# A change to a kernel

A Trainium2 kernel in raw Bass. Each change is traced through the code before it is run; then its result is given, and at the end why.

## The inputs

From the reference program:

~~~python
kernel_name = 'mk_gnn_resnorm_d2_gnn_r32_6f61de'
~~~

The reference program's inputs, by name, type and shape:

~~~text
x: float32 [25000, 160]
src: int32 [25000]
dst: int32 [25000]
edge_attr_4: float32 [25000, 4]
edge_attr_64: float32 [25000, 64]
edge_attr_8: float32 [25000, 8]
node_vec1: float32 [25000, 1]
L0_gnn_W1_0: float32 [64, 64]
L0_gnn_W1_1: float32 [32, 32]
L0_gnn_Wfc1: float32 [8, 64]
L0_gnn_Wfc2: float32 [64, 64]
L0_gnn_Wfc3: float32 [64, 224]
L0_gnn_W2_0: float32 [96, 64]
L0_gnn_W2_1: float32 [128, 32]
L0_gnn_Wsc0: float32 [64, 64]
L0_gnn_Wsc1: float32 [32, 32]
L0_gnn_g0: float32 [64]
L0_gnn_g1: float32 [32]
L1_gnn_lin1_ws: float32 [64, 64]
L1_gnn_lin1_wv: float32 [32, 32]
L1_gnn_fc_w1: float32 [64, 64]
L1_gnn_fc_w2: float32 [64, 224]
L1_gnn_sc_ws: float32 [64, 96]
L1_gnn_sc_wv: float32 [32, 32]
L1_gnn_lin2_ws: float32 [96, 96]
L1_gnn_lin2_wv: float32 [128, 32]
~~~

## The kernel

This version passes the check below.

~~~python
from contextlib import ExitStack
import concourse.bass as bass
import concourse.mybir as mybir
from concourse.alu_op_type import AluOpType as ALU
ACT = mybir.ActivationFunctionType
F32 = mybir.dt.float32
I32 = mybir.dt.int32
AX_X = mybir.AxisListType.X
P = 128
TILES = 4
ROWS = P * TILES
N_NODES = 25000
GROUPS = -(-N_NODES // ROWS)
N_PAD = GROUPS * ROWS
COLS = GROUPS * TILES
TABLES = 2
S_IN, V_IN, XYZ = 64, 32, 3
V3 = V_IN * XYZ
F_IN = S_IN + V3
HID = 64
W_ALL = 2 * S_IN + 3 * V_IN
OUT_S = (64, 96)
ATTR = (8, 64)
SLOT = 256
BANK = 512
EPS = 1e-5
NEIGHBOURS = 16.0
HIDDEN_SCALE = (ATTR[0] ** -0.5, ATTR[1] ** -0.5)
def _columns(widths):
    at, out = 0, {}
    for name, n in widths:
        out[name] = (at, at + n)
        at += n
    return out, at
WEIGHT_COLS, WEIGHT_WIDTH = _columns([
    ("node_s0", 64 + 64), ("node_v0", 2 * V3), ("node_s1", 96 + 64), ("node_v1", 2 * V3),
    ("fc1_0", HID), ("fc2_0", HID), ("edge_w0", W_ALL), ("fc1_1", HID), ("edge_w1", W_ALL),
    ("outA0", V_IN + 64), ("outB0", 64 + V3), ("outC0", V3),
    ("outA1", V_IN + 96), ("outB1", 96 + V3), ("outC1", V3)])
class Group:
    def __init__(self, half, parity):
        self.half, self.parity = half, parity
        self.index = 2 * half + parity
        self.static = isinstance(half, int)
        self.reuses = not (self.static and half <= 0)
        self.is_first = self.static and self.index == 0
        self.is_last = self.static and self.index == GROUPS - 1
    def at(self, offset):
        halves, parity = divmod(self.parity + offset, 2)
        g = Group(self.half + halves, parity)
        return None if g.static and not 0 <= g.index < GROUPS else g
    def done(self, layer=0):
        return layer * GROUPS + self.index + 1
    def uses(self, layer=0):
        return layer * ((GROUPS + 1 - self.parity) // 2) + self.half + 1
def walk(eng, *stages):
    def step(g):
        for offset, stage in stages:
            if g.at(offset) is not None:
                stage(g.at(offset))
    for first in range(-max(offset for offset, _ in stages), 4):
        step(Group(first // 2, first % 2))
    with eng.Fori(2, GROUPS // 2) as i:
        step(Group(i, 0))
        step(Group(i, 1))
    for last in range(GROUPS - 1, GROUPS - min(0, min(offset for offset, _ in stages))):
        step(Group(last // 2, last % 2))
def build(nc, t, out):
    ctx = ExitStack()
    with ctx:
        def sb(name, shape, dt=F32):
            return ctx.enter_context(nc.sbuf_tensor(name, shape, dt))
        def ps(name, shape):
            return ctx.enter_context(nc.psum_tensor(name, shape, F32))
        def sem(name):
            return ctx.enter_context(nc.semaphore(name))
        def sem2(name):
            return [sem(f"{name}{b}") for b in range(2)]
        def dram(name, shape):
            return nc.dram_tensor(name, shape, F32).ap()
        h_tab = [dram("h_tab0", (N_PAD, F_IN)), dram("h_tab1", (N_PAD, F_IN))]
        ACC_W = [OUT_S[0] + V3, OUT_S[1] + V3]
        acc_tab = [[dram(f"acc_tab{l}{k}", (N_PAD + P, ACC_W[l])) for k in range(TABLES)] for l in range(2)]
        x1_tab = dram("x1_tab", (N_PAD, F_IN))
        def rows(tab, g):
            r0 = g.index * ROWS
            return tab[bass.ds(r0, ROWS), :].rearrange("(p j) f -> p (j f)", j=TILES)
        W = sb("W", [P, WEIGHT_WIDTH])
        ident = sb("ident", [P, P])
        before = sb("before", [P, P])
        gain = sb("gain", [P, F_IN])
        eps = sb("eps", [P, 1])
        dump_row = sb("dump_row", [P, 1])
        zeros = sb("zeros", [P, TILES * ACC_W[1]])
        idx_i = [sb("src_i", [P, COLS], I32), sb("dst_i", [P, COLS], I32)]
        idx_f = [sb("src_f", [P, COLS]), sb("dst_f", [P, COLS])]
        repeats = sb("repeats", [P, 2, TILES])
        to_dump = sb("to_dump", [P, 2, COLS])
        sh = sb("sh", [P, COLS, 5])
        node_a = sb("node_a", [P, COLS])
        read_now = sb("read_now", [P, 2, TILES], I32)
        add_now = sb("add_now", [P, 2, TILES], I32)
        dump_part = sb("dump_part", [P, TILES])
        read_now_ready, add_now_ready, dump_part_ready = sem("read_now_ready"), sem("add_now_ready"), sem("dump_part_ready")
        zero1_out = sem("zero1_out")
        def weight(name, p0, p1):
            c0, c1 = WEIGHT_COLS[name]
            return W[p0:p1, c0:c1]
        idx_row = sb("idx_row", [P, 2, ROWS], I32)
        xs = sb("xs", [S_IN, 2, ROWS])
        xv = sb("xv", [V3, 2, ROWS])
        sc_sb = sb("sc_sb", [P, 2, TILES, ACC_W[1]])
        h_sb = sb("h_sb", [P, 2, TILES, F_IN])
        junk = sb("junk", [P, TILES, P])
        hg = sb("hg", [P, 2, TILES, F_IN])
        attr = sb("attr", [HID, 2, ROWS])
        hidden = sb("hidden", [P, ROWS])
        U = sb("U", [P, 2, TILES, 288])
        crossed = sb("crossed", [P, TILES, V3])
        prod = sb("prod", [P, TILES, 352])
        prodT = sb("prodT", [P, 3, ROWS])
        same = sb("same", [P, 2, TILES, P])
        pw_sb = sb("pw_sb", [P, TILES, V_IN])
        spread = sb("spread", [P, TILES, V3])
        msg = sb("msg", [P, TILES, ACC_W[1]])
        merged = sb("merged", [P, 2, TILES, ACC_W[1]])
        accs = sb("accs", [P, 2, TABLES, TILES * ACC_W[1]])
        xin = sb("xin", [P, 2, TILES, F_IN])
        y = sb("y", [P, 2, TILES, F_IN])
        total = sb("total", [P, 2, TILES, ACC_W[1]])
        sq = sb("sq", [P, TILES, F_IN])
        ms = sb("ms", [P, 2, 2, TILES])
        rms = sb("rms", [P, 2, 2, TILES])
        stats = sb("stats", [P, TILES, 6])
        mv = sb("mv", [P, TILES, 2])
        std = sb("std", [P, TILES])
        x1 = sb("x1", [P, 2, TILES, F_IN])
        psum = ps("psum", [P, 8 * BANK])
        consts_ready, weights_in, weights_zero, weights_ready = (
            sem("consts_ready"), sem("weights_in"), sem("weights_zero"), sem("weights_ready"))
        tables_in = sem("tables_in")
        idx_float, phase_end = sem("idx_float"), sem("phase_end")
        xT_in, idx_row_in = sem2("xT_in"), sem2("idx_row_in")
        node_mm, sc_evac, h_evac = sem("node_mm"), sem("sc_evac"), sem("h_evac")
        sc_out, h_out, zero_out = sem2("sc_out"), sem2("h_out"), sem("zero_out")
        counted, to_dump_ready = sem("counted"), sem("to_dump_ready")
        attr_in, hg_in = sem2("attr_in"), sem2("hg_in")
        h1_mm, h1_act, h2_mm, h2_act, w_mm = (sem("h1_mm"), sem("h1_act"), sem("h2_mm"), sem("h2_act"), sem("w_mm"))
        u_dot, u_ready = sem("u_dot"), sem("u_ready")
        prod_ready, prod_tr, prodT_ready = sem("prod_ready"), sem("prod_tr"), sem("prodT_ready")
        out_mm, pw_ready, s_ready, spread_ready, msg_ready = (
            sem("out_mm"), sem("pw_ready"), sem("s_ready"), sem("spread_ready"), sem("msg_ready"))
        same_ready, merge_mm = sem("same_ready"), sem("merge_mm")
        added = [sem(f"added{k}") for k in range(TABLES)]
        acc_in, x_in, x1_out = sem2("acc_in"), sem2("x_in"), sem2("x1_out")
        prod_part, merged_half = sem("prod_part"), sem("merged_half")
        sig = sb("sig", [P, TILES, OUT_S[1]])
        sq_ready, rms_ready, std_ready = sem("sq_ready"), sem("rms_ready"), sem("std_ready")
        ms_ready, var_ready, x1_ready = sem("ms_ready"), sem("var_ready"), sem("x1_ready")
        x1_tr, x1T_ready = sem("x1_tr"), sem("x1T_ready")
        total_sum, total_ready, sig_ready, gated = sem("total_sum"), sem("total_ready"), sem("sig_ready"), sem("gated")
        scaled, y_sum, bn_done, inverse_rms, inverse_std = (
            sem("scaled"), sem("y_sum"), sem("bn_done"), sem("inverse_rms"), sem("inverse_std"))
        ENGINES = 5
        def next_phase(eng, k):
            eng.drain().then_inc(phase_end, 1)
            eng.wait_ge(phase_end, ENGINES * k)
        waits_held = sem("waits_held")
        def hold(eng):
            eng.sem_inc(waits_held, 1)
        def blocks(name, p0, c0, src):
            first = WEIGHT_COLS[name][0]
            return [(W[p0 + V_IN * c:p0 + V_IN * (c + 1), first + c0 + V_IN * c:first + c0 + V_IN * (c + 1)], src)
                    for c in range(XYZ)]
        def part(name, p0, p1, c0, c1, src):
            first = WEIGHT_COLS[name][0]
            return [(W[p0:p1, first + c0:first + c1], src)]
        weight_dmas = []
        for l in range(2):
            sc, scv, lin, linv = t[f"sc_s{l}"], t[f"sc_v{l}"], t[f"lin_s{l}"], t[f"lin_v{l}"]
            os_ = OUT_S[l]
            weight_dmas += part(f"node_s{l}", 0, S_IN, 0, S_IN, lin)
            weight_dmas += part(f"node_s{l}", 0, S_IN, S_IN, S_IN + os_, sc)
            weight_dmas += blocks(f"node_v{l}", 0, 0, scv) + blocks(f"node_v{l}", 0, V3, linv)
            fc, q0 = t[f"fc_w{l}"], HID * (1 - l)
            for c0, c1, f0 in ((0, 64, 64), (64, 128, 0), (128, W_ALL, 128)):
                weight_dmas += part(f"edge_w{l}", q0, q0 + HID, c0, c1, fc[:, f0:f0 + c1 - c0])
            o_s, o_v = t[f"out_s{l}"], t[f"out_v{l}"]
            weight_dmas += part(f"outA{l}", 0, 64, 0, V_IN, o_v[0:64, :])
            weight_dmas += part(f"outA{l}", 64, 128, V_IN, V_IN + os_, o_s[0:64, :])
            weight_dmas += part(f"outB{l}", V3, P, 0, os_, o_s[64:96, :])
            weight_dmas += blocks(f"outB{l}", 0, os_, o_v[64:96, :]) + blocks(f"outC{l}", 0, 0, o_v[96:128, :])
        weight_dmas += part("fc1_0", 0, ATTR[0], 0, HID, t["fc1_0"])
        weight_dmas += part("fc2_0", 0, HID, 0, HID, t["fc2_0"])
        weight_dmas += part("fc1_1", 0, HID, 0, HID, t["fc1_1"])
        scales = []
        for l in range(2):
            def cols(name, a, b):
                c = WEIGHT_COLS[name][0]
                return (c + a, c + b)
            os_ = OUT_S[l]
            f_s = (96 * NEIGHBOURS) ** -0.5
            f_v = (128 * NEIGHBOURS) ** -0.5
            scales += [(cols(f"node_s{l}", 0, os_ + S_IN), S_IN ** -0.5), (cols(f"node_v{l}", 0, 2 * V3), V_IN ** -0.5),
                       (cols(f"edge_w{l}", 0, 160), HID ** -0.5),
                       (cols(f"edge_w{l}", 160, 192), (HID * 3) ** -0.5),
                       (cols(f"edge_w{l}", 192, 224), (HID * 2) ** -0.5),
                       (cols(f"outA{l}", 0, V_IN), f_v), (cols(f"outA{l}", V_IN, V_IN + os_), f_s),
                       (cols(f"outB{l}", 0, os_), f_s), (cols(f"outB{l}", os_, os_ + V3), f_v),
                       (cols(f"outC{l}", 0, V3), f_v)]
        def node_psum(base, j, a, b):
            return psum[:, (base + j) * BANK + a:(base + j) * BANK + b]
        def node_psum4(base, a, b):
            return psum[:, base * BANK:(base + TILES) * BANK].rearrange("p (j c) -> p j c", j=TILES)[:, :, a:b]
        H1_PS = psum[0:HID, 0:BANK]
        H2_PS = psum[HID:P, 0:BANK]
        W_PS = psum[:, BANK:3 * BANK].rearrange("p (j c) -> p j c", c=SLOT)
        T_PS = [psum[:, 3 * BANK:4 * BANK], psum[:, 4 * BANK:5 * BANK]]
        O_PS = psum[:, 5 * BANK:7 * BANK].rearrange("p (j c) -> p j c", c=SLOT)
        M_PS = psum[:, 7 * BANK:8 * BANK].rearrange("p (j c) -> p j c", c=SLOT)
        CHUNKS = ((0, 128), (128, 256), (256, 352))
        block = ctx.enter_context(nc.Block())
        @block.sync
        def _(sp):
            for k in range(2):
                sp.dma_start(idx_i[k][:], t[("src", "dst")[k] + "_cols"][:]).then_inc(tables_in, 16)
            sp.dma_start(sh[:], t["sh"].rearrange("p (c k) -> p c k", k=5)).then_inc(tables_in, 16)
            sp.dma_start(node_a[:], t["node_a"]).then_inc(tables_in, 16)
            sp.dma_start(gain[:], t["gain"].partition_broadcast(P)).then_inc(tables_in, 16)
            sp.wait_ge(weights_zero, 1)
            for dst, src in weight_dmas:
                sp.dma_start(dst, src).then_inc(weights_in, 16)
            def load_nodes(g):
                b = g.parity
                if g.reuses:
                    sp.wait_ge(node_mm, g.done() - 2)
                sp.dma_start(xs[:, b, :], t["xT"][g.index, 0:S_IN, :]).then_inc(xT_in[b], 16)
                sp.dma_start(xv[:, b, :], t["xT"][g.index, S_IN:F_IN, :]).then_inc(xT_in[b], 16)
            walk(sp, (0, load_nodes))
            next_phase(sp, 1)
            def load_edges(layer):
                k_add = ("src", "dst")[layer] + "_rows"
                def step(g):
                    b = g.parity
                    if g.reuses:
                        sp.wait_ge(h1_mm, g.done(layer) - 2)
                        sp.wait_ge(same_ready, g.done(layer) - 2)
                    sp.dma_start(attr[0:ATTR[layer], b, :], t[f"attrT{layer}"][g.index]).then_inc(attr_in[b], 16)
                    sp.dma_start(idx_row[:, b, :], t[k_add][g.index, :].partition_broadcast(P)).then_inc(attr_in[b], 16)
                    if layer == 0:
                        for k in range(1, TABLES):
                            sp.dma_start(rows(acc_tab[1][k], g), zeros[:, 0:TILES * ACC_W[1]]).then_inc(zero1_out, 16)
                walk(sp, (0, step))
            def load_sums(layer, x_src):
                w = ACC_W[layer]
                def step(g):
                    b = g.parity
                    if g.reuses:
                        sp.wait_ge(total_sum, g.done(layer) - 2)
                        sp.wait_ge(y_sum, g.done(layer) - 2)
                    for k in range(TABLES):
                        sp.dma_start(accs[:, b, k, 0:TILES * w], rows(acc_tab[layer][k], g)).then_inc(acc_in[b], 16)
                    sp.dma_start(xin[:, b, :, :].rearrange("p j f -> p (j f)"), rows(x_src, g)).then_inc(x_in[b], 16)
                walk(sp, (0, step))
            load_edges(0)
            sp.wait_ge(zero1_out, 16 * GROUPS * (TABLES - 1))
            next_phase(sp, 2)
            load_sums(0, t["x"])
            next_phase(sp, 3)
            load_edges(1)
            next_phase(sp, 4)
            load_sums(1, x1_tab)
            next_phase(sp, 5)
        @block.gpsimd
        def _(pool):
            pool.memset(W[:], 0.0).then_inc(weights_zero, 1)
            pool.memset(ident[:], 0.0).then_inc(consts_ready, 1)
            pool.memset(before[:], 1.0).then_inc(consts_ready, 1)
            pool.memset(eps[:], EPS).then_inc(consts_ready, 1)
            pool.memset(zeros[:], 0.0).then_inc(consts_ready, 1)
            pool.iota(dump_row[:], pattern=[[0, 1]], base=N_PAD, channel_multiplier=1,
                      allow_small_or_imprecise_dtypes=True).then_inc(consts_ready, 1)
            pool.wait_ge(consts_ready, 5)
            pool.affine_select(out=ident[:], in_=ident[:], compare_op=ALU.not_equal, fill=1.0, base=0,
                               pattern=[[-1, P]], channel_multiplier=1).then_inc(consts_ready, 1)
            pool.affine_select(out=before[:], in_=before[:], compare_op=ALU.is_gt, fill=0.0, base=0,
                               pattern=[[-1, P]], channel_multiplier=1).then_inc(consts_ready, 1)
            next_phase(pool, 1)
            def edges(layer):
                gather_by = idx_i[1 - layer]
                w = ACC_W[layer]
                def indices(g):
                    b = g.parity
                    if g.reuses:
                        pool.wait_ge(prod_ready, g.done(layer) - 2)
                        pool.wait_ge(u_ready, g.done(layer) - 2)
                    pool.tensor_copy(read_now[:, b, :], gather_by[:, bass.ds(g.index * TILES, TILES)]) \
                        .then_inc(read_now_ready, 1)
                    pool.wait_ge(read_now_ready, g.done(layer))
                    hold(pool)
                def gather(g, tiles):
                    b = g.parity
                    for j in tiles:
                        pool.indirect_dma_start(
                            out=hg[:, b, j, :], out_offset=None, in_=h_tab[layer][:, :],
                            in_offset=bass.IndirectOffsetOnAxis(ap=read_now[:, b, j:j + 1], axis=0)) \
                            .then_inc(hg_in[b], 16)
                def scatter(g, q):
                    b = g.parity
                    pool.wait_ge(add_now_ready, g.done(layer))
                    pool.wait_ge(merged_half, 2 * (g.done(layer) - 1) + q + 1)
                    hold(pool)
                    for j in range(2 * q, 2 * q + 2):
                        k = j % TABLES
                        before_this = layer * COLS // TABLES + g.index * (TILES // TABLES) + j // TABLES
                        if not g.static or before_this:
                            pool.wait_ge(added[k], 16 * before_this)
                            hold(pool)
                        pool.indirect_dma_start(
                            out=acc_tab[layer][k][:, :],
                            out_offset=bass.IndirectOffsetOnAxis(ap=add_now[:, b, j:j + 1], axis=0),
                            in_=merged[:, b, j, 0:w], in_offset=None, compute_op=ALU.add).then_inc(added[k], 16)
                walk(pool, (1, indices), (1, lambda g: gather(g, (0, 1))), (-2, lambda g: scatter(g, 0)),
                     (1, lambda g: gather(g, (2, 3))), (-2, lambda g: scatter(g, 1)))
                for k in range(TABLES):
                    pool.wait_ge(added[k], 16 * (layer + 1) * COLS // TABLES)
            def totals(layer):
                w = ACC_W[layer]
                def step(g):
                    b, n = g.parity, g.done(layer)
                    pool.wait_ge(acc_in[b], 16 * TABLES * g.uses(layer))
                    if g.reuses:
                        if layer == 0:
                            pool.wait_ge(sq_ready, n - 2)
                            pool.wait_ge(x1_ready, n - 2)
                        else:
                            pool.wait_ge(gated, g.done() - 2)
                    tot = total[:, b].rearrange("p j f -> p (j f)")[:, 0:TILES * w]
                    pool.tensor_tensor(tot, accs[:, b, 0, 0:TILES * w], accs[:, b, 1, 0:TILES * w], ALU.add) \
                        .then_inc(total_sum, 1)
                    pool.wait_ge(total_sum, n)
                    tot = tot.rearrange("p (j f) -> p j f", j=TILES)
                    if layer == 0:
                        factor = gain[:].unsqueeze(1).broadcast_to([P, TILES, w])
                    else:
                        factor = node_a[:, bass.ds(g.index * TILES, TILES)].unsqueeze(2).broadcast_to([P, TILES, w])
                    pool.tensor_tensor(y[:, b] if layer == 0 else tot, tot, factor, ALU.mult).then_inc(total_ready, 1)
                walk(pool, (0, step))
            edges(0)
            next_phase(pool, 2)
            totals(0)
            next_phase(pool, 3)
            edges(1)
            next_phase(pool, 4)
            totals(1)
            next_phase(pool, 5)
        @block.scalar
        def _(act):
            act.wait_ge(consts_ready, 7)
            for l in range(2):
                for k in range(TABLES):
                    act.dma_start(acc_tab[l][k][N_PAD:N_PAD + P, :], zeros[:, 0:ACC_W[l]]).then_inc(zero_out, 16)
            def project_out(layer, g, base):
                b, w = g.parity, ACC_W[layer]
                act.wait_ge(node_mm, g.done(layer))
                if g.reuses:
                    act.wait_ge(sc_out[b], 16 * (g.uses(layer) - 1))
                sc_buf = sc_sb[:, b].rearrange("p j f -> p (j f)")[:, 0:TILES * w]
                act.activation(sc_buf.rearrange("p (j f) -> p j f", j=TILES), node_psum4(base, S_IN, S_IN + w),
                               ACT.Copy).then_inc(sc_evac, 1)
                act.wait_ge(sc_evac, g.done(layer))
                act.dma_start(rows(acc_tab[layer][0], g), sc_buf).then_inc(sc_out[b], 16)
                if layer == 0:
                    for k in range(1, TABLES):
                        act.dma_start(rows(acc_tab[0][k], g), zeros[:, 0:TILES * w]).then_inc(zero_out, 16)
            def features_out(layer, g):
                b = g.parity
                act.wait_ge(h_evac, g.done(layer))
                act.dma_start(rows(h_tab[layer], g), h_sb[:, b].rearrange("p j f -> p (j f)")).then_inc(h_out[b], 16)
            def stores_landed(layer):
                for b in range(2):
                    last = (layer + 1) * ((GROUPS + 1 - b) // 2)
                    act.wait_ge(sc_out[b], 16 * last)
                    act.wait_ge(h_out[b], 16 * last)
                act.wait_ge(zero_out, 16 * (2 * TABLES + GROUPS * (TABLES - 1)))
            walk(act, (0, lambda g: project_out(0, g, TILES * g.parity)), (-1, lambda g: features_out(0, g)))
            stores_landed(0)
            next_phase(act, 1)
            def edges(layer):
                os_, w = OUT_S[layer], ACC_W[layer]
                def first_silu(g):
                    n = g.done(layer)
                    act.wait_ge(h1_mm, n)
                    act.activation(hidden[0:HID, :], H1_PS, ACT.Silu, scale=HIDDEN_SCALE[layer]).then_inc(h1_act, 1)
                def second_silu(g):
                    act.wait_ge(h2_mm, g.done(0))
                    act.activation(hidden[HID:P, :], H2_PS, ACT.Silu, scale=HID ** -0.5).then_inc(h2_act, 1)
                def turned_out(g, c):
                    n3 = 3 * (g.done(layer) - 1) + c + 1
                    n_rows = CHUNKS[c][1] - CHUNKS[c][0]
                    act.wait_ge(prod_tr, n3)
                    act.activation(prodT[0:n_rows, c, :], T_PS[c % 2][0:n_rows, :], ACT.Copy).then_inc(prodT_ready, 1)
                def merged_out(g):
                    b = g.parity
                    if g.reuses:
                        for k in range(TABLES):
                            base = layer * COLS // TABLES
                            act.wait_ge(added[k], 16 * (base + (g.index - 1) * (TILES // TABLES)))
                    for q in range(2):
                        act.wait_ge(merge_mm, 2 * (g.done(layer) - 1) + q + 1)
                        act.activation(merged[:, b, 2 * q:2 * q + 2, 0:w], M_PS[:, :, 0:w], ACT.Copy) \
                            .then_inc(merged_half, 1)
                def message_out(g):
                    n = g.done(layer)
                    act.wait_ge(out_mm, n)
                    if not g.is_first:
                        act.wait_ge(spread_ready, n - 1)
                    act.activation(pw_sb[:], O_PS[:, :, 0:V_IN], ACT.Copy).then_inc(pw_ready, 1)
                    if not g.is_first:
                        act.wait_ge(merge_mm, 2 * (n - 1))
                    act.activation(msg[:, :, 0:os_], O_PS[:, :, V_IN:V_IN + os_], ACT.Copy).then_inc(s_ready, 1)
                walk(act, (1, first_silu), (0, lambda g: turned_out(g, 0)), (0, lambda g: turned_out(g, 1)),
                     (0, lambda g: turned_out(g, 2)), *[(1, second_silu)] * (1 - layer), (-1, merged_out),
                     (0, message_out))
            edges(0)
            next_phase(act, 2)
            def squares(g):
                act.wait_ge(total_sum, g.done())
                if not g.is_first:
                    act.wait_ge(ms_ready, g.done() - 1)
                act.activation(sq[:].rearrange("p j f -> p (j f)"),
                               total[:, g.parity].rearrange("p j f -> p (j f)")[:, 0:TILES * F_IN],
                               ACT.Square).then_inc(sq_ready, 1)
            def root_mean_squares(g):
                b = g.parity
                act.wait_ge(ms_ready, g.done())
                for k, n_channels in enumerate((S_IN, V_IN)):
                    act.activation(rms[:, b, k, :], ms[:, b, k, :], ACT.Sqrt, bias=eps[:, 0:1],
                                   scale=1.0 / n_channels).then_inc(rms_ready, 1)
            def deviation(layer, g):
                act.wait_ge(var_ready, g.done(layer))
                act.activation(std[:], mv[:, :, 1], ACT.Sqrt, bias=eps[:, 0:1], scale=1.0).then_inc(std_ready, 1)
            def store_nodes(layer, g):
                act.wait_ge(x1_ready, g.done(layer))
                dst = x1_tab if layer == 0 else out
                act.dma_start(rows(dst, g), x1[:, g.parity].rearrange("p j f -> p (j f)")).then_inc(x1_out[g.parity], 16)
            def turned_nodes(g):
                act.wait_ge(x1_tr, g.done())
                act.activation(xs[:, 0, :], psum[0:S_IN, 0:BANK], ACT.Copy).then_inc(x1T_ready, 1)
                act.activation(xv[:, 0, :], psum[0:V3, BANK:2 * BANK], ACT.Copy).then_inc(x1T_ready, 1)
            walk(act, (-1, lambda g: deviation(0, g)), (1, squares), (-1, lambda g: store_nodes(0, g)),
                 (-1, turned_nodes), (1, root_mean_squares), (-1, lambda g: project_out(1, g, 2)),
                 (-2, lambda g: features_out(1, g)))
            stores_landed(1)
            for b in range(2):
                act.wait_ge(x1_out[b], 16 * ((GROUPS + 1 - b) // 2))
            next_phase(act, 3)
            edges(1)
            next_phase(act, 4)
            def gates(g):
                act.wait_ge(total_ready, g.done(1))
                if not g.is_first:
                    act.wait_ge(gated, g.done() - 1)
                act.activation(sig[:], total[:, g.parity, :, 0:OUT_S[1]], ACT.Sigmoid).then_inc(sig_ready, 1)
            walk(act, (-1, lambda g: deviation(1, g)), (1, gates), (-1, lambda g: store_nodes(1, g)))
            for b in range(2):
                act.wait_ge(x1_out[b], 16 * 2 * ((GROUPS + 1 - b) // 2))
            next_phase(act, 5)
        @block.vector
        def _(dve):
            dve.wait_ge(weights_in, 16 * len(weight_dmas))
            for (c0, c1), f in scales:
                dve.tensor_scalar(W[:, c0:c1], W[:, c0:c1], f, None, ALU.mult).then_inc(weights_ready, 1)
            dve.wait_ge(tables_in, 16 * 5)
            dve.wait_ge(consts_ready, 7)
            for k in range(2):
                dve.tensor_copy(idx_f[k][:], idx_i[k][:]).then_inc(idx_float, 1)
            dve.wait_ge(idx_float, 2)
            def node_features(g):
                b = g.parity
                dve.wait_ge(node_mm, g.done())
                if g.reuses:
                    dve.wait_ge(h_out[b], 16 * (g.uses() - 1))
                dve.wait_ge(sc_evac, g.done())
                dve.tensor_copy(h_sb[:, b, :, 0:S_IN], node_psum4(TILES * b, 0, S_IN))
                dve.tensor_copy(h_sb[:, b, :, S_IN:F_IN], node_psum4(TILES * b, S_IN + ACC_W[0], F_IN + ACC_W[0])) \
                    .then_inc(h_evac, 1)
            walk(dve, (0, node_features))
            for k in range(2):
                dve.tensor_scalar(to_dump[:, k], idx_f[k][:], -1.0, dump_row[:, 0:1], ALU.mult, ALU.add) \
                    .then_inc(to_dump_ready, 1)
            dve.wait_ge(to_dump_ready, 2)
            next_phase(dve, 1)
            def edges(layer):
                os_, w = OUT_S[layer], ACC_W[layer]
                def edge_sh(g, k, n, width):
                    v = sh[:, bass.ds(g.index * TILES, TILES), k:k + n]
                    return v.unsqueeze(3).broadcast_to([P, TILES, n, width])
                def directions(g):
                    b, n = g.parity, g.done(layer)
                    s, v = hg[:, b, :, 0:S_IN], hg[:, b, :, S_IN:F_IN].rearrange("p j (c u) -> p j c u", c=XYZ)
                    cross = U[:, b, :, 192:288].rearrange("p j (c u) -> p j c u", c=XYZ)
                    other = crossed[:].rearrange("p j (c u) -> p j c u", c=XYZ)
                    dve.wait_ge(hg_in[b], 16 * TILES * g.uses(layer))
                    dve.tensor_tensor(U[:, b, :, 0:F_IN], hg[:, b], edge_sh(g, 0, 1, F_IN)[:, :, 0, :], ALU.mult)
                    dve.tensor_tensor(cross[:, :, 0:2], v[:, :, 1:3], edge_sh(g, 3, 2, V_IN), ALU.mult)
                    dve.tensor_tensor(cross[:, :, 2:3], v[:, :, 0:1], edge_sh(g, 2, 1, V_IN), ALU.mult)
                    dve.tensor_tensor(other[:, :, 1:3], v[:, :, 0:2], edge_sh(g, 3, 2, V_IN), ALU.mult)
                    dve.tensor_tensor(other[:, :, 0:1], v[:, :, 2:3], edge_sh(g, 2, 1, V_IN), ALU.mult) \
                        .then_inc(u_dot, 1)
                    dve.wait_ge(u_dot, 4 * (n - 1) + 1)
                    dve.tensor_tensor(cross, cross, other, ALU.subtract).then_inc(u_dot, 1)
                    dve.wait_ge(u_dot, 4 * (n - 1) + 2)
                    dve.tensor_tensor(other, v, edge_sh(g, 1, 3, V_IN), ALU.mult).then_inc(u_dot, 1)
                    dve.wait_ge(u_dot, 4 * (n - 1) + 3)
                    dot = U[:, b, :, 160:192]
                    dve.tensor_tensor(dot, other[:, :, 0], other[:, :, 1], ALU.add).then_inc(u_dot, 1)
                    dve.wait_ge(u_dot, 4 * n)
                    dve.tensor_tensor(dot, dot, other[:, :, 2], ALU.add).then_inc(u_ready, 1)
                def same_rows(g):
                    b, n = g.parity, g.done(layer)
                    dve.wait_ge(attr_in[b], 32 * g.uses(layer))
                    if g.reuses:
                        dve.wait_ge(merge_mm, 2 * (n - 2))
                    own = idx_f[layer][:, bass.ds(g.index * TILES, TILES)].unsqueeze(2).broadcast_to([P, TILES, P])
                    idx_q = idx_row[:, b, :].rearrange("p (j q) -> p j q", j=TILES)
                    if layer or not g.is_first:
                        dve.wait_ge(counted, TILES * (n - 1))
                    for j in range(TILES):
                        dve.scalar_tensor_tensor(
                            out=junk[:, j, :], in0=idx_q[:, j, :],
                            scalar=idx_f[layer][:, bass.ds(g.index * TILES + j, 1)], in1=before[:], op0=ALU.is_equal,
                            op1=ALU.mult, accum_out=repeats[:, b, j:j + 1]).then_inc(counted, 1)
                    dve.tensor_tensor(same[:, b], idx_q, own, ALU.is_equal).then_inc(same_ready, 1)
                def rows_to_add(g):
                    b, n = g.parity, g.done(layer)
                    dve.wait_ge(counted, TILES * n)
                    cols = bass.ds(g.index * TILES, TILES)
                    dve.scalar_tensor_tensor(out=dump_part[:], in0=repeats[:, b, :], scalar=1.0,
                                             in1=to_dump[:, layer, cols], op0=ALU.min, op1=ALU.mult) \
                        .then_inc(dump_part_ready, 1)
                    dve.wait_ge(dump_part_ready, n)
                    if g.reuses:
                        base = layer * COLS // TABLES
                        for k in range(TABLES):
                            dve.wait_ge(added[k], 16 * (base + (g.index - 1) * (TILES // TABLES)))
                    dve.tensor_tensor(add_now[:, b, :], dump_part[:], idx_f[layer][:, cols], ALU.add) \
                        .then_inc(add_now_ready, 1)
                def products(g):
                    b, n = g.parity, g.done(layer)
                    dve.wait_ge(w_mm, n)
                    dve.wait_ge(u_ready, n)
                    dve.tensor_tensor(prod[:, :, 0:64], W_PS[:, :, 0:64], hg[:, b, :, 0:S_IN], ALU.mult)
                    dve.tensor_tensor(prod[:, :, 64:128], W_PS[:, :, 64:128], U[:, b, :, 0:64], ALU.mult) \
                        .then_inc(prod_part, 1)
                    def spread_w(c0):
                        return W_PS[:, :, c0:c0 + V_IN].unsqueeze(2).broadcast_to([P, TILES, XYZ, V_IN])
                    def xyz(ap):
                        return ap.rearrange("p j (c u) -> p j c u", c=XYZ)
                    dve.tensor_tensor(xyz(prod[:, :, 128:224]), spread_w(128), xyz(U[:, b, :, 64:160]), ALU.mult)
                    dve.tensor_tensor(prod[:, :, 224:256], W_PS[:, :, 160:192], U[:, b, :, 160:192], ALU.mult) \
                        .then_inc(prod_part, 1)
                    dve.tensor_tensor(xyz(prod[:, :, 256:352]), spread_w(192), xyz(U[:, b, :, 192:288]), ALU.mult) \
                        .then_inc(prod_ready, 1)
                def messages(g):
                    n = g.done(layer)
                    dve.wait_ge(pw_ready, n)
                    pw = pw_sb[:].unsqueeze(2).broadcast_to([P, TILES, XYZ, V_IN])
                    dve.tensor_tensor(spread[:].rearrange("p j (c u) -> p j c u", c=XYZ), pw,
                                      edge_sh(g, 1, 3, V_IN), ALU.mult).then_inc(spread_ready, 1)
                    dve.wait_ge(spread_ready, n)
                    dve.wait_ge(s_ready, n)
                    if not g.is_first:
                        dve.wait_ge(merge_mm, 2 * (n - 1))
                    dve.tensor_tensor(msg[:, :, os_:w], O_PS[:, :, V_IN + os_:V_IN + w], spread[:], ALU.add) \
                        .then_inc(msg_ready, 1)
                walk(dve, (0, products), (-1, messages), (-1, rows_to_add), (1, directions), (1, same_rows))
            edges(0)
            next_phase(dve, 2)
            def sum_squares(g):
                b = g.parity
                dve.wait_ge(sq_ready, g.done())
                dve.tensor_reduce(ms[:, b, 0, :], sq[:, :, 0:S_IN], AX_X, ALU.add)
                dve.tensor_reduce(ms[:, b, 1, :], sq[:, :, S_IN:F_IN], AX_X, ALU.add).then_inc(ms_ready, 1)
            def invert_rms(g):
                dve.wait_ge(rms_ready, 2 * g.done())
                dve.reciprocal(rms[:, g.parity], rms[:, g.parity]).then_inc(inverse_rms, 1)
            def scale_by_rms(g):
                b = g.parity
                dve.wait_ge(inverse_rms, g.done())
                dve.wait_ge(total_ready, g.done())
                for k, (a, c) in enumerate(((0, S_IN), (S_IN, F_IN))):
                    dve.tensor_tensor(y[:, b, :, a:c], y[:, b, :, a:c],
                                      rms[:, b, k, :].unsqueeze(2).broadcast_to([P, TILES, c - a]), ALU.mult) \
                        .then_inc(scaled, 1)
            def gate(g):
                b, n = g.parity, g.done(1)
                dve.wait_ge(total_ready, n)
                dve.wait_ge(sig_ready, n - GROUPS)
                dve.tensor_tensor(y[:, b, :, 0:S_IN], total[:, b, :, 0:S_IN], sig[:, :, 0:S_IN], ALU.mult)
                gates = sig[:, :, S_IN:OUT_S[1]].unsqueeze(2).broadcast_to([P, TILES, XYZ, V_IN])
                dve.tensor_tensor(y[:, b, :, S_IN:F_IN].rearrange("p j (c u) -> p j c u", c=XYZ),
                                  total[:, b, :, OUT_S[1]:ACC_W[1]].rearrange("p j (c u) -> p j c u", c=XYZ),
                                  gates, ALU.mult).then_inc(gated, 1)
            def add_and_moments(layer, g):
                b, n = g.parity, g.done(layer)
                dve.wait_ge(gated if layer else scaled, n - GROUPS if layer else 2 * n)
                dve.wait_ge(x_in[b], 16 * g.uses(layer))
                dve.tensor_tensor(y[:, b], y[:, b], xin[:, b], ALU.add).then_inc(y_sum, 1)
                dve.wait_ge(y_sum, n)
                for j in range(TILES):
                    last = dve.bn_stats(stats[:, j, :], y[:, b, j, :])
                last.then_inc(bn_done, 1)
                if layer or not g.is_first:
                    dve.wait_ge(x1_ready, n - 1)
                dve.wait_ge(bn_done, n)
                hold(dve)
                for j in range(TILES):
                    last = dve.bn_aggr(mv[:, j, :], stats[:, j, :])
                last.then_inc(var_ready, 1)
            def normalise(layer, g):
                b, n = g.parity, g.done(layer)
                dve.wait_ge(std_ready, n)
                dve.reciprocal(std[:], std[:]).then_inc(inverse_std, 1)
                dve.wait_ge(inverse_std, n)
                if layer or g.reuses:
                    dve.wait_ge(x1_out[b], 16 * (g.uses(layer) - 1))
                for j in range(TILES):
                    last = dve.tensor_scalar(x1[:, b, j, :], y[:, b, j, :], mv[:, j, 0:1], std[:, j:j + 1],
                                             ALU.subtract, ALU.mult)
                last.then_inc(x1_ready, 1)
            def features1(g):
                b = g.parity
                dve.wait_ge(node_mm, g.done(1))
                dve.wait_ge(sc_evac, g.done(1))
                dve.wait_ge(h_out[b], 16 * (g.uses(1) - 1))
                a = node_a[:, bass.ds(g.index * TILES, TILES)].unsqueeze(2)
                dve.tensor_tensor(h_sb[:, b, :, 0:S_IN], node_psum4(2, 0, S_IN),
                                  a.broadcast_to([P, TILES, S_IN]), ALU.mult)
                dve.tensor_tensor(h_sb[:, b, :, S_IN:F_IN], node_psum4(2, S_IN + ACC_W[1], F_IN + ACC_W[1]),
                                  a.broadcast_to([P, TILES, V3]), ALU.mult).then_inc(h_evac, 1)
            walk(dve, (0, invert_rms), (-1, lambda g: normalise(0, g)), (0, scale_by_rms), (1, sum_squares),
                 (0, lambda g: add_and_moments(0, g)), (-2, features1))
            next_phase(dve, 3)
            edges(1)
            next_phase(dve, 4)
            walk(dve, (-1, lambda g: normalise(1, g)), (0, gate), (0, lambda g: add_and_moments(1, g)))
            next_phase(dve, 5)
        @block.tensor
        def _(pe):
            pe.wait_ge(weights_ready, len(scales))
            def project(layer, base, b, last_sem):
                os_, w = OUT_S[layer], ACC_W[layer]
                ws, wv = weight(f"node_s{layer}", 0, S_IN), weight(f"node_v{layer}", 0, V3)
                for j in range(TILES):
                    s, v = xs[:, b, j * P:(j + 1) * P], xv[:, b, j * P:(j + 1) * P]
                    pe.matmul(node_psum(base, j, 0, S_IN + os_), s, ws, start=True, stop=True)
                    last = pe.matmul(node_psum(base, j, S_IN + os_, w + F_IN), v, wv, start=True, stop=True)
                last.then_inc(last_sem, 1)
            def nodes_in(g):
                b = g.parity
                pe.wait_ge(xT_in[b], 32 * g.uses())
                if g.reuses:
                    pe.wait_ge(sc_evac, g.done() - 2)
                    pe.wait_ge(h_evac, g.done() - 2)
                project(0, TILES * b, b, node_mm)
            walk(pe, (0, nodes_in))
            next_phase(pe, 1)
            def edges(layer):
                os_, w = OUT_S[layer], ACC_W[layer]
                k1 = ATTR[layer]
                h0 = HID * (1 - layer)
                def hidden1(g):
                    b, n = g.parity, g.done(layer)
                    pe.wait_ge(attr_in[b], 32 * g.uses(layer))
                    hold(pe)
                    pe.matmul(H1_PS, weight(f"fc1_{layer}", 0, k1), attr[0:k1, b, :], start=True, stop=True) \
                        .then_inc(h1_mm, 1)
                def hidden2(g):
                    pe.wait_ge(h1_act, g.done(0))
                    hold(pe)
                    pe.matmul(H2_PS, weight("fc2_0", 0, HID), hidden[0:HID, :], start=True, stop=True).then_inc(h2_mm, 1)
                def edge_weights(g):
                    n = g.done(layer)
                    pe.wait_ge(h1_act if layer else h2_act, n)
                    for j in range(TILES):
                        last = pe.matmul(W_PS[:, j, 0:W_ALL], hidden[h0:h0 + HID, j * P:(j + 1) * P],
                                         weight(f"edge_w{layer}", h0, h0 + HID), start=True, stop=True)
                    last.then_inc(w_mm, 1)
                def turn(g, c):
                    n = g.done(layer)
                    c0, c1 = CHUNKS[c]
                    if c == 2:
                        pe.wait_ge(prod_ready, n)
                        pe.wait_ge(prodT_ready, 3 * (n - 1) + 1)
                    else:
                        pe.wait_ge(prod_part, 2 * (n - 1) + c + 1)
                    for j in range(TILES):
                        last = pe.transpose(T_PS[c % 2][0:c1 - c0, j * P:(j + 1) * P], prod[:, j, c0:c1], ident[:])
                    last.then_inc(prod_tr, 1)
                def project_messages(g):
                    n = g.done(layer)
                    pe.wait_ge(prodT_ready, 3 * n)
                    if not g.is_first:
                        pe.wait_ge(msg_ready, n - 1)
                        pe.wait_ge(s_ready, n - 1)
                    for j in range(TILES):
                        def pT(c, n_rows):
                            return prodT[0:n_rows, c, j * P:(j + 1) * P]
                        pe.matmul(O_PS[:, j, 0:V_IN + os_], pT(0, P), weight(f"outA{layer}", 0, P),
                                  start=True, stop=False, skip_group_check=True)
                        pe.matmul(O_PS[:, j, V_IN:V_IN + w], pT(1, P), weight(f"outB{layer}", 0, P),
                                  start=False, stop=False, skip_group_check=True)
                        last = pe.matmul(O_PS[:, j, V_IN + os_:V_IN + w], pT(2, V3), weight(f"outC{layer}", 0, V3),
                                         start=False, stop=True, skip_group_check=True)
                    last.then_inc(out_mm, 1)
                def merge(g):
                    b, n = g.parity, g.done(layer)
                    pe.wait_ge(same_ready, n)
                    pe.wait_ge(msg_ready, n)
                    pe.wait_ge(s_ready, n)
                    for q in range(2):
                        if q or not g.is_first:
                            pe.wait_ge(merged_half, 2 * (n - 1) + q)
                        for r in range(2):
                            j = 2 * q + r
                            last = pe.matmul(M_PS[:, r, 0:w], same[:, b, j, :], msg[:, j, 0:w], start=True, stop=True)
                        last.then_inc(merge_mm, 1)
                walk(pe, (1, hidden1), (0, lambda g: turn(g, 0)), (0, lambda g: turn(g, 1)), (0, lambda g: turn(g, 2)),
                     *[(1, hidden2)] * (1 - layer), (-1, merge), (1, edge_weights), (0, project_messages))
            edges(0)
            next_phase(pe, 2)
            def nodes_turn(g):
                b, n = g.parity, g.done(0)
                pe.wait_ge(x1_ready, n)
                hold(pe)
                for j in range(TILES):
                    pe.transpose(psum[0:S_IN, j * P:(j + 1) * P], x1[:, b, j, 0:S_IN], ident[:])
                    last = pe.transpose(psum[0:V3, BANK + j * P:BANK + (j + 1) * P], x1[:, b, j, S_IN:F_IN], ident[:])
                last.then_inc(x1_tr, 1)
                pe.wait_ge(x1T_ready, 2 * n)
                if not g.is_first:
                    pe.wait_ge(sc_evac, g.done(1) - 1)
                    pe.wait_ge(h_evac, g.done(1) - 1)
                project(1, 2, 0, node_mm)
            walk(pe, (0, nodes_turn))
            next_phase(pe, 3)
            edges(1)
            next_phase(pe, 4)
            next_phase(pe, 5)
INS = ("x", "xT", "src_cols", "dst_cols", "src_rows", "dst_rows", "sh", "node_a", "attrT0", "attrT1", "gain",
       "sc_s0", "sc_v0", "lin_s0", "lin_v0", "fc1_0", "fc2_0", "fc_w0", "out_s0", "out_v0",
       "sc_s1", "sc_v1", "lin_s1", "lin_v1", "fc1_1", "fc_w1", "out_s1", "out_v1")
def kernel(x, src, dst, edge_attr_4, edge_attr_64, edge_attr_8, node_vec1, L0_gnn_W1_0, L0_gnn_W1_1, L0_gnn_Wfc1,
           L0_gnn_Wfc2, L0_gnn_Wfc3, L0_gnn_W2_0, L0_gnn_W2_1, L0_gnn_Wsc0, L0_gnn_Wsc1, L0_gnn_g0, L0_gnn_g1,
           L1_gnn_lin1_ws, L1_gnn_lin1_wv, L1_gnn_fc_w1, L1_gnn_fc_w2, L1_gnn_sc_ws, L1_gnn_sc_wv, L1_gnn_lin2_ws,
           L1_gnn_lin2_wv):
    import numpy as np
    import concourse.bacc as bacc
    from concourse.bass_utils import run_bass_kernel_spmd
    extra = N_PAD - N_NODES
    def padded(a, fill=0):
        return np.pad(np.asarray(a), ((0, extra),) + ((0, 0),) * (a.ndim - 1), constant_values=fill)
    def by_component(a):
        v = a[:, S_IN:].reshape(-1, V_IN, XYZ).transpose(0, 2, 1).reshape(-1, V3)
        return np.concatenate([a[:, :S_IN], v], 1)
    def columns(a):
        return a.reshape((COLS, P) + a.shape[1:]).swapaxes(0, 1).reshape(P, -1)
    xp = padded(by_component(np.asarray(x)))
    src_p, dst_p = padded(src, N_NODES), padded(dst, N_NODES)
    sh = padded(edge_attr_4)
    v = {
        "x": xp,
        "xT": xp.reshape(GROUPS, P, TILES, F_IN).transpose(0, 3, 2, 1).reshape(GROUPS, F_IN, ROWS),
        "src_cols": columns(src_p), "dst_cols": columns(dst_p),
        "src_rows": src_p.reshape(GROUPS, ROWS), "dst_rows": dst_p.reshape(GROUPS, ROWS),
        "sh": columns(np.concatenate([sh, sh[:, 1:2]], 1)),
        "node_a": padded(node_vec1).reshape(GROUPS, P, TILES).transpose(1, 0, 2).reshape(P, COLS),
        "attrT0": padded(edge_attr_8).reshape(GROUPS, ROWS, ATTR[0]).transpose(0, 2, 1),
        "attrT1": padded(edge_attr_64).reshape(GROUPS, ROWS, ATTR[1]).transpose(0, 2, 1),
        "gain": np.concatenate([np.asarray(L0_gnn_g0)] + [np.asarray(L0_gnn_g1)] * XYZ),
        "sc_s0": L0_gnn_Wsc0, "sc_v0": L0_gnn_Wsc1, "lin_s0": L0_gnn_W1_0, "lin_v0": L0_gnn_W1_1,
        "fc1_0": L0_gnn_Wfc1, "fc2_0": L0_gnn_Wfc2, "fc_w0": L0_gnn_Wfc3, "out_s0": L0_gnn_W2_0,
        "out_v0": L0_gnn_W2_1,
        "sc_s1": L1_gnn_sc_ws, "sc_v1": L1_gnn_sc_wv, "lin_s1": L1_gnn_lin1_ws, "lin_v1": L1_gnn_lin1_wv,
        "fc1_1": L1_gnn_fc_w1, "fc_w1": L1_gnn_fc_w2, "out_s1": L1_gnn_lin2_ws, "out_v1": L1_gnn_lin2_wv,
    }
    nc = bacc.Bacc("TRN2", target_bir_lowering=False, num_devices=1)
    arrays, aps = {}, {}
    for name in INS:
        a = np.ascontiguousarray(v[name])
        arrays["in_" + name] = a
        aps[name] = nc.dram_tensor("in_" + name, a.shape, mybir.dt.from_np(a.dtype), kind="ExternalInput").ap()
    out = nc.dram_tensor("out_nodes", (N_PAD, F_IN), F32, kind="ExternalOutput").ap()
    build(nc, aps, out)
    got = run_bass_kernel_spmd(nc, [arrays], core_ids=[0]).results[0]["out_nodes"][:N_NODES]
    vectors = got[:, S_IN:].reshape(-1, XYZ, V_IN).transpose(0, 2, 1).reshape(-1, V3)
    return np.concatenate([got[:, :S_IN], vectors], 1)
~~~

## The check

Each version is built for the chip and then run in the instruction-level simulator with its race detector on. The run must end, and the outputs must be finite and agree with the reference within bounds. A version can fail by a data race, a semaphore race, a deadlock, NaN or inf, wrong values, a read of memory that it has not written, or a refusal by the build. The simulator fills memory that was never written with NaN and refuses most reads of bytes that still belong to an earlier tile.

## Change 1, to the kernel above

~~~diff
--- before.py
+++ after.py
@@ -132,8 +132,8 @@
         ms = sb("ms", [P, 2, 2, TILES])
         rms = sb("rms", [P, 2, 2, TILES])
         stats = sb("stats", [P, TILES, 6])
-        mv = sb("mv", [P, TILES, 2])
-        std = sb("std", [P, TILES])
+        mv = sb("mv", [P, 2, TILES, 2])
+        std = sb("std", [P, 2, TILES])
         x1 = sb("x1", [P, 2, TILES, F_IN])
         psum = ps("psum", [P, 8 * BANK])
         consts_ready, weights_in, weights_zero, weights_ready = (
@@ -332,13 +332,14 @@
                     if g.reuses:
                         if layer == 0:
                             pool.wait_ge(sq_ready, n - 2)
-                            pool.wait_ge(x1_ready, n - 2)
                         else:
                             pool.wait_ge(gated, g.done() - 2)
                     tot = total[:, b].rearrange("p j f -> p (j f)")[:, 0:TILES * w]
                     pool.tensor_tensor(tot, accs[:, b, 0, 0:TILES * w], accs[:, b, 1, 0:TILES * w], ALU.add) \
                         .then_inc(total_sum, 1)
                     pool.wait_ge(total_sum, n)
+                    if layer == 0 and g.reuses:
+                        pool.wait_ge(x1_ready, n - 2)
                     tot = tot.rearrange("p (j f) -> p j f", j=TILES)
                     if layer == 0:
                         factor = gain[:].unsqueeze(1).broadcast_to([P, TILES, w])
@@ -439,7 +440,7 @@
                                    scale=1.0 / n_channels).then_inc(rms_ready, 1)
             def deviation(layer, g):
                 act.wait_ge(var_ready, g.done(layer))
-                act.activation(std[:], mv[:, :, 1], ACT.Sqrt, bias=eps[:, 0:1], scale=1.0).then_inc(std_ready, 1)
+                act.activation(std[:, g.parity], mv[:, g.parity, :, 1], ACT.Sqrt, bias=eps[:, 0:1], scale=1.0).then_inc(std_ready, 1)
             def store_nodes(layer, g):
                 act.wait_ge(x1_ready, g.done(layer))
                 dst = x1_tab if layer == 0 else out
@@ -448,9 +449,9 @@
                 act.wait_ge(x1_tr, g.done())
                 act.activation(xs[:, 0, :], psum[0:S_IN, 0:BANK], ACT.Copy).then_inc(x1T_ready, 1)
                 act.activation(xv[:, 0, :], psum[0:V3, BANK:2 * BANK], ACT.Copy).then_inc(x1T_ready, 1)
-            walk(act, (-1, lambda g: deviation(0, g)), (1, squares), (-1, lambda g: store_nodes(0, g)),
-                 (-1, turned_nodes), (1, root_mean_squares), (-1, lambda g: project_out(1, g, 2)),
-                 (-2, lambda g: features_out(1, g)))
+            walk(act, (-1, lambda g: deviation(0, g)), (1, squares), (-2, lambda g: store_nodes(0, g)),
+                 (-2, turned_nodes), (1, root_mean_squares), (-3, lambda g: project_out(1, g, 2)),
+                 (-3, lambda g: features_out(1, g)))
             stores_landed(1)
             for b in range(2):
                 act.wait_ge(x1_out[b], 16 * ((GROUPS + 1 - b) // 2))
@@ -462,7 +463,7 @@
                 if not g.is_first:
                     act.wait_ge(gated, g.done() - 1)
                 act.activation(sig[:], total[:, g.parity, :, 0:OUT_S[1]], ACT.Sigmoid).then_inc(sig_ready, 1)
-            walk(act, (-1, lambda g: deviation(1, g)), (1, gates), (-1, lambda g: store_nodes(1, g)))
+            walk(act, (-1, lambda g: deviation(1, g)), (1, gates), (-2, lambda g: store_nodes(1, g)))
             for b in range(2):
                 act.wait_ge(x1_out[b], 16 * 2 * ((GROUPS + 1 - b) // 2))
             next_phase(act, 5)
@@ -597,6 +598,8 @@
                 b, n = g.parity, g.done(1)
                 dve.wait_ge(total_ready, n)
                 dve.wait_ge(sig_ready, n - GROUPS)
+                if g.reuses:
+                    dve.wait_ge(x1_ready, n - 2)
                 dve.tensor_tensor(y[:, b, :, 0:S_IN], total[:, b, :, 0:S_IN], sig[:, :, 0:S_IN], ALU.mult)
                 gates = sig[:, :, S_IN:OUT_S[1]].unsqueeze(2).broadcast_to([P, TILES, XYZ, V_IN])
                 dve.tensor_tensor(y[:, b, :, S_IN:F_IN].rearrange("p j (c u) -> p j c u", c=XYZ),
@@ -611,22 +614,20 @@
                 for j in range(TILES):
                     last = dve.bn_stats(stats[:, j, :], y[:, b, j, :])
                 last.then_inc(bn_done, 1)
-                if layer or not g.is_first:
-                    dve.wait_ge(x1_ready, n - 1)
                 dve.wait_ge(bn_done, n)
                 hold(dve)
                 for j in range(TILES):
-                    last = dve.bn_aggr(mv[:, j, :], stats[:, j, :])
+                    last = dve.bn_aggr(mv[:, b, j, :], stats[:, j, :])
                 last.then_inc(var_ready, 1)
             def normalise(layer, g):
                 b, n = g.parity, g.done(layer)
                 dve.wait_ge(std_ready, n)
-                dve.reciprocal(std[:], std[:]).then_inc(inverse_std, 1)
+                dve.reciprocal(std[:, b], std[:, b]).then_inc(inverse_std, 1)
                 dve.wait_ge(inverse_std, n)
                 if layer or g.reuses:
                     dve.wait_ge(x1_out[b], 16 * (g.uses(layer) - 1))
                 for j in range(TILES):
-                    last = dve.tensor_scalar(x1[:, b, j, :], y[:, b, j, :], mv[:, j, 0:1], std[:, j:j + 1],
+                    last = dve.tensor_scalar(x1[:, b, j, :], y[:, b, j, :], mv[:, b, j, 0:1], std[:, b, j:j + 1],
                                              ALU.subtract, ALU.mult)
                 last.then_inc(x1_ready, 1)
             def features1(g):
@@ -639,12 +640,12 @@
                                   a.broadcast_to([P, TILES, S_IN]), ALU.mult)
                 dve.tensor_tensor(h_sb[:, b, :, S_IN:F_IN], node_psum4(2, S_IN + ACC_W[1], F_IN + ACC_W[1]),
                                   a.broadcast_to([P, TILES, V3]), ALU.mult).then_inc(h_evac, 1)
-            walk(dve, (0, invert_rms), (-1, lambda g: normalise(0, g)), (0, scale_by_rms), (1, sum_squares),
-                 (0, lambda g: add_and_moments(0, g)), (-2, features1))
+            walk(dve, (0, invert_rms), (1, sum_squares), (0, scale_by_rms), (-3, features1),
+                 (0, lambda g: add_and_moments(0, g)), (-1, lambda g: normalise(0, g)))
             next_phase(dve, 3)
             edges(1)
             next_phase(dve, 4)
-            walk(dve, (-1, lambda g: normalise(1, g)), (0, gate), (0, lambda g: add_and_moments(1, g)))
+            walk(dve, (0, gate), (0, lambda g: add_and_moments(1, g)), (-1, lambda g: normalise(1, g)))
             next_phase(dve, 5)
         @block.tensor
         def _(pe):
~~~

### Trace

**Step 1. The hunks.**
- `mv` becomes `[P, 2, TILES, 2]` and `std` becomes `[P, 2, TILES]`, one half per parity.
- Pool `totals(0)`: the `x1_ready >= n - 2` wait moves from before the add into `total[b]` to just before the multiply into `y[b]`.
- `deviation` indexes both buffers by `g.parity`.
- The ScalarE layer 0 walk moves `store_nodes` and `turned_nodes` to -2, and `project_out` and `features_out` to -3.
- The ScalarE layer 1 walk moves `store_nodes` to -2.
- `gate` gains `x1_ready >= n - 2` when `g.reuses`.
- `add_and_moments` loses `x1_ready >= n - 1`; `bn_aggr` and `normalise` index by parity.
- Both DVE walks are reordered: `normalise` comes last and `features1` is at -3, before `add_and_moments`.

**Step 2. Shapes and space.** `mv[:, b, :, 1]` and `std[:, b]` are both `[P, 4]`. `mv[:, b, j, 0:1]` and `std[:, b, j:j + 1]` are `[P, 1]` scalars in SBUF, both fp32. The growth is 48 bytes per partition, and the large buffers add up to about 150 KB, so space is settled.

**Step 3. Walk bounds.** GROUPS is 49. With offsets from -3 to 1, the static head runs steps -1..3, the loop 4..47 and the tail 48..51. Offset -3 gives group 0 at step 3, group 1 at the loop's first step (`divmod(-3, 2)` is (-2, 1), so half is 0), and group 48 at step 51. A dynamic group 1 counts as `reuses`. Its `sc_out[1]` wait is 16*(24+1-1), already reached in phase 1. Group 0 stays static, so `is_first` stays right. Every group is visited once.

**Step 4. Deadlock in phase 3, middle step i.** ScalarE step i:
- `deviation(i-1)` needs `bn_aggr(i-1)`, DVE step i-1.
- `squares(i+1)` needs Pool add(i+1), which follows multiply(i). That needs `normalise(i-2)`, DVE step i-1. The SP load for i+1 needs `y_sum` of i-1, also DVE step i-1.
- `turned_nodes(i-2)` needs the PE past `project` of i-3, which needs `sc_evac` and `h_evac` of i-4. Both belong to step i-1.
- `root_mean_squares(i+1)` needs `sum_squares(i+1)`, which DVE reaches after `invert_rms(i)`, whose input ScalarE made at step i-1.
- `project_out(i-3)` needs `node_mm` of i-3, already issued by the PE.
- `features_out(i-3)` needs `features1(i-3)`, which follows `scale_by_rms(i)` on DVE.

DVE step i waits for squares(i+1), `total_ready` of i, `sc_evac` of i-3 and `std_ready` of i-1. ScalarE gives each at step i or earlier, without needing the end of DVE step i. No cycle.

**Step 5. Head and tail.** DVE step 3 runs `features1(0)`, needing `project_out(0)` at ScalarE step 3, behind `turned_nodes(1)`; `normalise(1)` ran at DVE step 2. At step 49 `store_nodes(47)` needs `normalise(47)`, DVE step 48. Step 50 handles `store_nodes(48)`, after `normalise(48)` at DVE step 49; step 51 finishes `features1(48)` and `features_out(48)`. The ends complete.

**Step 6. Is `total[b]` overwritten while Pool's own multiply of i-2 reads it?** The early x1 wait used to cover this. Now add(i) waits `acc_in[b]`, whose DMA SP issued after `y_sum >= n - 2`. `y_sum` of i-2 follows `scaled`, which follows `total_ready` of i-2. The multiply has finished. ScalarE's read is covered by `sq_ready >= n - 2`.

**Step 7. `y[b]`.** Multiply(i) writes it after `x1_ready >= n - 2`, so `normalise(i-2)` has read it. For i = 2, n = 3 and the wait is 1, exactly group 0. In layer 1 `gate` does the same with `done(1) - 2`; groups 0 and 1 follow the phase barriers.

**Step 8. Is `x1[b]` overwritten under the PE?** `normalise(i)` runs at DVE step i+1 and waits `x1_out[b]`, which covers only the store. PE transposes of group i-2 also read it. `features1(i-2)` sits earlier in that same DVE step, and its `node_mm` wait follows those transposes. For i = 2 it is `features1(0)` at step 3. This order is held.

**Step 9. `xs[:, 0]` and `xv[:, 0]`.** `turned_nodes(i-2)` now writes before `project_out(i-3)` waits for `node_mm`. Does `project` of i-3 still read them? `turned_nodes` waits `x1_tr`, set by the last transpose of i-2, which the PE issues after `project` of i-3. The Trainium skill, in its TensorE page, says matmuls start and complete in program order, and a transpose is a matmul. The reads are over.

**Step 10. PSUM.** Transposes use banks 0 and 1, `project` banks 2 to 5. Transposes of i-1 follow the `x1T_ready` wait for i-2. `project` of i-2 waits for `sc_evac` and `h_evac` of i-3. `features1` waits `sc_evac`, so ScalarE and DVE do not share a bank at once.

**Step 11. `stats`, now without an intervening `normalise(i-1)`.** `bn_stats(i)` rewrites what `bn_aggr(i-1)` reads. DVE waits `y_sum >= n` first, raised by an add issued after `bn_aggr(i-1)` on the strict FIFO DVE queue. In layer 0 it is independently covered: `features1(i-3)` waits `sc_evac`, raised after `deviation(i-1)` saw `var_ready`. In layer 1 the `y_sum` wait carries it, the same use of a later completion as `last.then_inc`.

**Step 12. `mv[b]` and `std[b]`.** `bn_aggr(i)` overwrites data of i-2. In layer 0 `total_ready` of i implies `x1_ready` of i-2; in layer 1 `gate` waits for it directly. ScalarE's read of `mv` is covered by `std_ready` within `normalise(i-2)`. `deviation(i)` writes `std[b]` after `var_ready` of i, hence after that normalise. The `reciprocal` in place is followed by the `inverse_std` wait.

**Step 13. `ms`, `rms`, `sq`.** `sum_squares(i+1)` overwrites `ms` of i-1, after `invert_rms(i)` waited both rms increments. `root_mean_squares(i+2)` waits `ms_ready` from DVE step i+1, after `scale_by_rms(i)`. `squares` keeps its `ms_ready` wait. All hold.

**Step 14. Phase 5 progress.** `gate(i)` needs `normalise(i-2)` from DVE step i-1 and gates(i) from ScalarE step i-1. `normalise(i-1)` needs `deviation(i-1)`, first in ScalarE step i, and the store of i-3, from ScalarE step i-1. It advances; step 50 stores group 48.

**Step 15. Semaphores for DMAs.** `x1_out[b]`, `h_out[b]` and `sc_out[b]` each have at most one transfer in flight: the producer of i waits for the full count of i-2. No wait is met by a mixture.

**Step 16. Weighing.** No fault was found. The riskiest new access is the write of `xs[:, 0]` in `turned_nodes` while `project` of the previous group may be reading; `act.wait_ge(x1_tr, g.done())` closes it. Next is `stats` in layer 1, closed by `dve.wait_ge(y_sum, n)`. The forecast is a pass.

Verdict before the run: it passes the check (chance of passing: 90 in 100).

### Result

The version passed the check.

## Why change 1 passed

A near version failed with a data race:

~~~text
RaceCondition: Single-core race (core 0)
WRITE(y) without proper synchronization with prior op READ(y) which is DVE instruction #3429, but this WRITE is only synchronized with DVE instructions through #3428.
Prior Instruction I-3536 : DVE TensorScalarPtr wait:S[x1_out0]>=400 out=[dt.float32@x1_set:[[1280, 128], [1, 160]]] in=[dt.float32@y_set:[[1280, 128], [1, 160]], dt.float32@mv_set:[[16, 128], [1, 1]], dt.float32@std_set:[[8, 128], [1, 1]]] op0=AluOpType.subtract reverse0=False op1=AluOpType.mult reverse1=False apply_transpose=False is_tensor_scalar_addr=False is_scalar_tensor_tensor=False is_tensor_tensor_scan=False negate_second_output=False 
[cut]
~~~

From that version to this one:

~~~diff
--- before.py
+++ after.py
@@ -599,4 +599,6 @@
                 dve.wait_ge(total_ready, n)
                 dve.wait_ge(sig_ready, n - GROUPS)
+                if g.reuses:
+                    dve.wait_ge(x1_ready, n - 2)
                 dve.tensor_tensor(y[:, b, :, 0:S_IN], total[:, b, :, 0:S_IN], sig[:, :, 0:S_IN], ALU.mult)
                 gates = sig[:, :, S_IN:OUT_S[1]].unsqueeze(2).broadcast_to([P, TILES, XYZ, V_IN])
~~~

The tightest place is `y` in phase 5. The new walk puts `normalise(1, g)` last, so `gate` of group 2 directly follows `normalise` of group 0 on DVE, and both use `y[:, 0]`. Before, `normalise` of group 0 ran ahead of `add_and_moments` of group 1, whose waits protected this ahead of `gate` of group 2: `dve.wait_ge(y_sum, n)`, on an add issued after that `normalise`, and again the removed `dve.wait_ge(x1_ready, n - 1)`, for `x1_ready` 50, which is group 0 done. Now `gate` waits for it itself: `dve.wait_ge(x1_ready, n - 2)` with n = 49 + 3 = 52, again 50.

The near version lacks exactly that wait. Its message names the prior read: a DVE instruction with `wait:S[x1_out0]>=400`, reading `y_set`, `mv_set` and `std_set`. Since 400 = 16 * 25, that is `normalise` of group 0 in layer 1. The write was ordered only through #3428, one short of #3429. The writer's line is cut; it is likely the `tensor_tensor` in `gate` for group 2. The rule comes from the message read with the line that mended it, which stands in `gate` on DVE: a same-engine overwrite there needs a completion wait covering the read or an explicit drain, and queue order is not enough.

In layer 0 Pool writes `y`, and the moved `pool.wait_ge(x1_ready, n - 2)` stands before that multiply. Whether the missing wait would corrupt data on a chip is not run; the Vector page measures stale read-after-write, not this overwrite.

The trace in hindsight. The forecast was right. Step 7 decided it: `y[b]` and the `gate` wait of `done(1) - 2`. Step 16 ranked `xs` and `stats` as riskier and left `y` out, while the near run shows `y` as the access that fails without its line.

Step 2 is false: "about 150 KB". The listed buffers add up to about 135,500 bytes per partition; the 48 bytes of growth are right.

Step 11 is false in "In layer 0 it is independently covered: features1(i-3)": for groups 1 and 2 no such group exists. There `squares`, issued after `deviation(i-1)`, feeds `sum_squares(i+1)`, and `y_sum` covers it anyway.

Step 4 is false in "ScalarE gives each": `total_ready` of i comes from Pool's multiply, which waits for `normalise(i-2)` of DVE step i-1, so the absence of a cycle still holds.

The pass settles for the checker the `stats` reuse, the `xs` rewrite and the absence of deadlock.

To carry over. When a walk is reordered and a completion wait is dropped, list every buffer that wait also protected, and find for each the wait that now covers the last read before the next same-parity write, even on the same engine.
